# A change to a kernel

A Trainium2 kernel in raw Bass. Each change is traced through the code before it is run; then its result is given, and at the end why.

## The inputs

From the reference program:

~~~python
kernel_name = 'mk_recurrent_d1_jaxref_r4_b4a310'
~~~

The reference program's inputs, by name, type and shape:

~~~text
L0_attn_x: float32 [8, 512, 512]
L0_attn_Wq: float32 [512, 512]
L0_attn_Wk: float32 [512, 512]
L0_attn_Wv: float32 [512, 512]
L0_attn_Wo: float32 [512, 512]
L0_ffn_w_fc: float32 [2048, 512]
L0_ffn_w_proj: float32 [512, 2048]
~~~

## The kernel

This version passes the check below. Parts that the changes do not touch are left out, as marked.

~~~python
from contextlib import ExitStack
import concourse.bass as bass
from concourse import mybir
F32 = mybir.dt.float32
F16 = mybir.dt.float16
BF16 = mybir.dt.bfloat16
ALU = mybir.AluOpType
ACT = mybir.ActivationFunctionType
AX_X = mybir.AxisListType.X
P = 128
NB, S, D = 8, 512, 512
H, DK = 16, 32
NF = DK // 2
F = 4 * D
NT = S // P
ND = D // P
FC = F // P
HS = P // NF
GH = P // DK
NG = H // GH
KS = 3 * DK
SPLITS = 3
KM = KS + SPLITS
INV_GROW = 4096.0
ROPE_SHRINK = 1.0 / 16
LN_EPS, BIT_EPS = 1e-5, 1e-6
MASKED = -1e30
LIFT = 1.5 * 2 ** 23
KEY_COLS = [0, 512, 1024, 896]
PROBS = 1280
ROUNDS = [(i, h, 1) for i in (3, 2) for h in range(H)]
ROUNDS += [r for h in range(0, H, 4) for r in ((0, h, 4), (1, h, 2), (1, h + 2, 2))]
NR = len(ROUNDS)
SHORT = [r for r in range(NR) if ROUNDS[r][0] == 0]
LONG = [r for r in range(NR) if ROUNDS[r][0] > 0]
SUM_LAG = 2
UP_BANKS = (1, 0, 2)
NUB = len(UP_BANKS)
S_BANKS = (3, 4, 5, 2, 1)
NSB = len(S_BANKS)
UP_END = {UP_BANKS[f % NUB]: f + 1 for f in range(FC)}
EARLY = 3
SQ_SLOTS = (0, 1, 3)
NSQ = len(SQ_SLOTS)
RESIDUAL_AFTER = {8: 2, 11: 3}
STATS_AFTER = (5, 7, 9, 11)
FIRST_STATS_AFTER = (9, 10, 11, 12)
BIAS_DVE = 4
IN_BANK_1 = LONG.index(max(r for r in range(NR) if S_BANKS[r % NSB] == 1)) + 1
N_ABS = 8
DOWN_MATMULS = 2 * FC
DOWN_BESIDE_SCORES = (NT - 1) * DOWN_MATMULS
EXP_COLS = [sum(n * ((i + 1) * P + 412) if i else 940 for i, _, n in ROUNDS[:r + 1]) for r in range(NR)]
DOWN_LEAD = (0, 0, 11, 13, 16)
DOWN_AFTER_ROUND = [DOWN_LEAD[r] if r < NSB else DOWN_LEAD[-1] + (DOWN_BESIDE_SCORES - DOWN_LEAD[-1]) * EXP_COLS[r - NSB] // EXP_COLS[-1]
                    for r in range(NR)]
KEEP_DOWN = tuple(1 + min(r for r in range(NR) if DOWN_AFTER_ROUND[r] >= (t + 1) * DOWN_MATMULS) for t in range(2))
DOWN_BESIDE_EXP = 12
LAST_BANKS = (3, 4, 5, 0)
DOWN_PER_HEAD = 4
DOWN_BEFORE_MAXIMA = DOWN_BESIDE_SCORES + 8
X_BANKS = (3, 4, 5, 2)
def program(nc, x, w_q, w_k, w_v, w_o, w_fc, w_proj, rope_cos, rope_sin, out, norm_row):
    with ExitStack() as ctx:
        def sb(name, shape, dt):
            return ctx.enter_context(nc.sbuf_tensor(name, shape, dt))
        def sem(name):
            return ctx.enter_context(nc.semaphore(name))
        qkT = sb("qkT", [P, 2, 2, ND, 2, 2, P], F16)
        voT = sb("voT", [P, 2, 2, ND, D], F16)
# ... lines 71 to 107 left out
        ctxT = sb("ctxT", [P, 2, NG, S], F16)
# ... lines 109 to 135 left out
        banks = ctx.enter_context(nc.psum_tensor("banks", [P, 8, 512], F32))
# ... lines 137 to 158 left out
        v_ps, v_ready = sem("v_ps"), sem("v_ready")
        wo_ps, scaled_ready, result_ready = sem("wo_ps"), sem("scaled_ready"), sem("result_ready")
# ... lines 161 to 177 left out
        S_Q, S_K, S_V, S_O, INV, EXP_SCALE, SVO = 0, 1, 2, 3, 4, 8, 9
        G_FC, G_PROJ, INV_G, DIV, INV_DIV, BIT_EPS_G, HALF_GP, MINUS_LIFT = 10, 11, 12, 13, 15, 17, 18, 19
        def col(c):
            return scl[:, c:c + 1]
# ... lines 182 to 190 left out
        TURNS_AFTER_V = [[], [4], [5], [6, 7]]
        TURNS_AFTER_QK = [[8, 9], [10, 11], [], [], fu[0:2], fu[2:3], fu[3:4], fu[4:5]]
        TURNS_IN_UP = {0: fu[5:7], 1: fu[7:8], 2: fu[8:10], 3: fu[10:11], 4: fu[11:12], 6: fu[12:13], 7: fu[13:14], 8: fu[14:15], 9: fu[15:16]}
        MADE_AFTER_ROPE = [fu[0:2], fu[2:5], fu[5:8], fu[8:12]]
        MADE_AFTER_UP = {3: fu[12:13], 4: fu[13:14], 5: fu[14:15], 6: fu[15:16]}
        PROJ_SUMS_BEFORE_ROPE = [(), (0, 1, 2), (3, 4), ()]
        KEPT_BEFORE_ROPE = [[], fu[0:2], fu[2:5], []]
        KEPT_IN_UP = {0: fu[5:7], 1: fu[7:8], 2: fu[8:10], 3: fu[10:11], 4: fu[11:12], 6: fu[12:13], 7: fu[13:14], 8: fu[14:15], 9: fu[15:16]}
        OUT_TURNS_AFTER_QK = [[], ou[0:1], ou[1:2], ou[2:3], ou[3:4], [], [], []]
        OUT_KEPT_BEFORE_ROPE = [ou[0:1], ou[1:3], ou[3:4], []]
        def turn_bank(u):
            if u < 3:
                return (6, 7, 0)[u]
            if n_first <= u < n_first + n_tern:
                return 6 if u % 2 == n_first % 2 else 0 if u < n_first + 4 else 3
            return 6 + (u + 1) % 2
        def ring(u):
            return rings[u >= n_first][:, u % 4]
        def rounded_unit(u):
            return rounded[u // 2 % 2][:, u % 2, :]
        def raw_part(unit):
            if unit[0] == "fc":
                return raw_fc[:, unit[1]:unit[1] + 2, :].rearrange("p o d -> p (o d)")
            return raw_proj[:, unit[1], unit[2] * 512:(unit[2] + 2) * 512]
        block = ctx.enter_context(nc.Block())
        @block.sync
        def _(sp):
            def load_weight(raw, w, n):
                sp.dma_start(raw, w.rearrange("(c p) d -> p c d", p=P)).then_inc(w_dma[n], 16)
# ... lines 220 to 226 left out
            def load_resid(b, t):
                if t >= 2:
                    sp.wait_ge(result_ready, b * NT + t - 1)
                sp.dma_start(resid[:, t % 2, :], x[b].rearrange("(t p) d -> t p d", p=P)[t]).then_inc(resid_dma[t % 2], 16)
            def store_result(b):
                for t in range(NT):
                    sp.wait_ge(result_ready, b * NT + t + 1)
                    sp.dma_start(out[b].rearrange("(t p) d -> t p d", p=P)[t], result[:, t, :]).then_inc(out_dma, 16)
                    if t + 2 < NT:
                        load_resid(b, t + 2)
            def spread_norms(b, first=False):
                sp.wait_ge(ln_ready, b + 1)
                for t in range(NT):
                    sp.dma_start(norm_row[t * P:(t + 1) * P], norm_c[:, t:t + 1]).then_inc(row_dma, 16)
                sp.wait_ge(row_dma, b * NT * 16 + NT * 16)
                if not first:
                    sp.wait_ge(invT_ready, b)
                sp.dma_start(norm_rows, norm_row.partition_broadcast(P)).then_inc(rows_dma, 16)
            def body(b, first=False, last=False):
                if not first:
                    load_resid(b - 1, 0)
                    load_resid(b - 1, 1)
                    if b == 1:
                        sp.wait_ge(xT_ps, 2 * NT)
                        load_weight(raw_attn[3], w_o, 3)
                for pair in range(4):
                    stack, heads = (q_stack, k_stack)[pair // 2], slice(HS * (pair % 2), HS * (pair % 2 + 1))
                    if pair == 0 and not first:
                        sp.wait_ge(st_ps, b * H)
                    if pair % 2 == 0 and first:
                        sp.wait_ge(w_unit_ready, n_first + FC // 4 * (1 + pair // 2))
                    if pair == 2 and first:
                        for row in range(KS, KM):
                            sp.dma_start(k_stack[row:row + 1, :, :], ones16[0:H * S // P, :]).then_inc(ones_dma, 16)
                    sp.wait_ge(rot_lo_ready, b * 8 + 2 * pair + 2)
                    order = ((0, 0, 1), (0, 1, 0))[pair // 2]
                    for third, part in enumerate(order):
                        for half in range(2):
                            row = third * DK + half * NF
                            sp.dma_start(stack[row:row + NF, heads, :], split_buf[:, pair % 2, 2 * part + half, :]
                                         ).then_inc(stack_dma[pair % 2], 16)
                def load_next():
                    sp.dma_start(x_sb, x[b + 1].rearrange("(t p) d -> p t d", p=P)).then_inc(x_dma, 16)
                if not last:
                    load_next()
                if not first:
                    store_result(b - 1)
                sp.wait_ge(maxT_ready, b + 1)
                sp.dma_start(q_stack[KS:KM, :, :], maxT[:, :]).then_inc(max_dma, 16)
                if not last:
                    spread_norms(b + 1)
# ... lines 278 to 282 left out
            body(NB - 1, last=True)
            sp.wait_ge(sums_read, NB)
            sp.dma_start(xhat, x[NB - 1].rearrange("(t p) d -> p t d", p=P)).then_inc(last_x_dma, 16)
            for t in range(NT):
                if t == 0:
                    sp.wait_ge(result_ready, (NB - 1) * NT + 1)
                else:
                    sp.wait_ge(last_ready, t)
                sp.dma_start(out[NB - 1].rearrange("(t p) d -> t p d", p=P)[t], result[:, t, :]).then_inc(out_dma, 16)
            sp.wait_ge(out_dma, NB * NT * 16)
        @block.tensor
        def _(pe):
# ... lines 295 to 309 left out
            def spread_largest(k, m, bank):
                pe.wait_ge(w_max_ready, k + 1)
                pe.matmul(banks[:, bank, 0:P], w_all[:, m:m + 1].broadcast_to([P, P]), ident32[:], start=True, stop=True).then_inc(w_max_all, 1)
            def add_magnitudes(m):
                pe.wait_ge(w_abs_ready, m + 1)
                pe.matmul(banks[:, 5 * m, 0:1], ones32[:].broadcast_to([P, P]), w_all[:, 4 + m:5 + m], start=True, stop=True
                          ).then_inc(w_abs_all, 1)
            def ternary_row_sums():
                pe.wait_ge(w_kept, n_first + n_tern)
                for f in range(FC):
                    mm = pe.matmul(banks[:, 7, :], ones16[:], projT[:, f, :], start=(f == 0), stop=(f == FC - 1))
                mm.then_inc(rowsum_ps, 1)
            def three_products(out_ap, hi_lo, n, key):
                for c in range(n):
                    for k, (a, r) in enumerate(((0, 0), (0, 1), (1, 0))):
                        lhs, rhs = hi_lo(a, r, c)
                        mm = pe.matmul(out_ap, lhs, rhs, start=(c == 0 and k == 0), stop=(c == n - 1 and k == 2))
                return mm
            def out_projection(b):
                for t in range(NT):
                    if t == 0:
                        pe.wait_ge(ctx_lo, b * NG + NG)
                    if t >= 2:
                        pe.wait_ge(scaled_ready, b * NT + t - 1)
                    three_products(banks[:, 6 + t % 2, :],
                                   lambda a, r, c: (ctxT[:, a, c, t * P:(t + 1) * P], voT[:, 1, r, c, :]),
                                   NG, "o").then_inc(wo_ps, 1)
            def turn_tokens(b, t, first=False):
                if t == 0 and not first:
                    pe.wait_ge(probs_ready, b * H - 1)
                if t == 3 and not first:
                    pe.wait_ge(probs_ready, b * H)
                pe.wait_ge(xhat_ready, b * NT + t + 1)
                for c in range(ND):
                    mm = pe.transpose(banks[:, X_BANKS[t], c * P:(c + 1) * P], xhat[:, t, c * P:(c + 1) * P], ident32[:])
                mm.then_inc(xT_ps, 1)
            def last_out_products(b, t, groups):
                for c in groups:
                    for k, (a, r) in enumerate(((0, 0), (0, 1), (1, 0))):
                        mm = pe.matmul(banks[:, LAST_BANKS[t], :], ctxT[:, a, c, t * P:(t + 1) * P], voT[:, 1, r, c, :],
                                       start=(c == 0 and k == 0), stop=(c == NG - 1 and k == 2))
                return mm
            def last_out_projection(b):
                pe.wait_ge(ctx_lo, b * NG + NG - 1)
                for t in range(NT):
                    last_out_products(b, t, range(1 if t < NT - 1 else 0, NG - 1))
                pe.wait_ge(ctx_lo, b * NG + NG)
                for t in range(NT):
                    last_out_products(b, t, range(NG - 1, NG)).then_inc(wo_ps, 1)
            def body(b, first=False, last=False):
                for t in range(NT):
# ... lines 361 to 365 left out
                    if t >= 2:
                        pe.wait_ge(v_ready, b * NT + t - 1)
                    three_products(banks[:, t % 2, :],
                                   lambda a, r, c: (xT[:, a, c, t * P:(t + 1) * P], voT[:, 0, r, c, :]),
# ... lines 370 to 393 left out
                def score_round(r):
                    i, h0, n = ROUNDS[r]
                    if S_BANKS[r % NSB] in UP_BANKS and r < NSB:
                        pe.wait_ge(sq_ready, b * FC + UP_END[S_BANKS[r % NSB]])
                    if r == 0:
                        for s in stack_dma:
                            pe.wait_ge(s, (b + 1) * 192)
                        pe.wait_ge(rope_prod_ready, b * 16 + 16)
                    if r - NSB in LONG:
                        pe.wait_ge(sum_ready, b * len(LONG) + LONG.index(r - NSB) + 1)
                    if r - NSB in SHORT:
                        pe.wait_ge(short_summed, b * len(SHORT) + SHORT.index(r - NSB) + 1)
                    keys = (i + 1) * P
                    bank = banks[:, S_BANKS[r % NSB], 0:n * keys]
                    for k in range(n):
                        pe.matmul(bank[:, k * keys:(k + 1) * keys], q_stack[0:KS, h0 + k, i * P:(i + 1) * P],
                                  k_stack[0:KS, h0 + k, 0:keys], start=(k == 0), stop=False)
                    if n == 1:
                        diagonal, mask = bank[:, i * P:keys], mask_q[:]
                    else:
                        diagonal = bank.rearrange("p (h k) -> p h k", h=n)[:, :, i * P:keys]
                        mask = mask_q[:].unsqueeze(1).broadcast_to([P, n, P])
                    pe.matmul(diagonal, ident16[:], mask, start=False, stop=True).then_inc(s_ps, 1)
                for f in range(FC):
                    if f < 2:
                        pe.wait_ge(v_ready, b * NT + 3 + f)
                    elif f < NUB:
                        pe.wait_ge(rope_prod_ready, b * 16 + 12)
                    else:
                        pe.wait_ge(sq_ready, b * FC + f - NUB + 1)
                    if first:
                        pe.wait_ge(w_kept, n_first + max(f // 2 + 1, 4))
# ... lines 426 to 432 left out
                    if first and f == 0:
                        add_magnitudes(1)
                    if f >= FC - EARLY:
                        score_round(f - (FC - EARLY))
                def down():
                    for t in range(NT):
                        if t == 0:
                            if not first:
                                pe.wait_ge(scaled_ready, b * NT)
                            pe.wait_ge(sq_ready, b * FC + FC - 2)
                        if t == 1 and first:
                            pe.wait_ge(rowsum_kept, 1)
                        if t >= 2:
                            pe.wait_ge(down_kept, b * 2 + t - 1)
                        order = [(f, part) for f in range(FC) for part in range(2)]
                        if t == NT - 1:
                            order = [(f, part) for part in range(2) for f in range(FC)]
                        for f, part in order:
                            if t == 0 and part == 0:
                                pe.wait_ge(hid_lo_ready, b * FC + f + 1)
                            lhs = hid[:, part, f, t * P:(t + 1) * P]
                            ends = dict(start=(f == 0 and part == 0), stop=(f == FC - 1 and part == 1))
                            if t < NT - 1:
                                pe.matmul(banks[:, 0, t:t + 1], lhs, ones16[:, 0:1], **ends)
                            mm = pe.matmul(banks[:, 6 + t % 2, :], lhs, projT[:, f, :], **ends)
                            if ends["stop"]:
                                mm.then_inc(down_ps, 1)
                            yield
                if first:
                    ternary_row_sums()
                downs = down()
                given = 0
                for r in range(NR):
                    if r >= EARLY:
                        score_round(r)
                    while given < DOWN_AFTER_ROUND[r]:
                        next(downs)
                        given += 1
                while given < DOWN_BEFORE_MAXIMA:
                    next(downs)
                    given += 1
                pe.wait_ge(max_split, b + 1)
                pe.wait_ge(sum_ready, b * len(LONG) + IN_BANK_1)
                for i in range(NT):
                    mm = pe.transpose(banks16[0:SPLITS * H, 1, i * P:(i + 1) * P],
# ... lines 478 to 481 left out
                        pe.matmul(banks[:, 0, NT - 1:NT], hid[:, part, f, S - P:S], ones16[:, 0:1],
                                  start=(f == 0 and part == 0), stop=(f == FC - 1 and part == 1))
                pe.wait_ge(sq_added, b * (FC - 1) + FC - 1)
                for t in range(NT):
                    mm = pe.matmul(banks[:, 0, NT + t:NT + t + 1], sq_sum[:, t * P:(t + 1) * P], ones32[:], start=True, stop=True)
                mm.then_inc(sq_ps, 1)
                while given < NT * DOWN_MATMULS - DOWN_BESIDE_EXP:
                    next(downs)
                    given += 1
                pe.wait_ge(sum_ready, b * len(LONG) + len(LONG))
                pe.wait_ge(short_summed, b * len(SHORT) + len(SHORT))
                def scores(h):
                    if h == 0 and first:
# ... lines 495 to 507 left out
                def turn_inverses():
                    pe.wait_ge(inv_split, b + 1)
                    pe.wait_ge(centred, b * NT + NT - 1)
                    for i in range(NT):
                        mm = pe.transpose(banks16[0:SPLITS * H, 6, i * P:(i + 1) * P],
                                          inv_parts[:, i].rearrange("p s h -> p (s h)"), ident16[:])
                    mm.then_inc(invT_ps, 1)
                def weigh(g, j):
# ... lines 516 to 519 left out
                    if j == 0:
                        if g == 0:
                            pe.wait_ge(invT_ready, b + 1)
                        else:
                            pe.wait_ge(ctx_ready, b * NG + g)
                    if j == 1:
                        if g == 0:
                            pe.wait_ge(centred, b * NT + NT)
                        pe.matmul(banks[:, 7, :], selector[:, GH * g:GH * (g + 1), :].rearrange("p h d -> p (h d)"), invT,
                                  start=True, stop=True).then_inc(spread_ps, 1)
                    at, n = KEY_COLS[j], S - j * P
                    for k in range(GH):
# ... lines 532 to 537 left out
                for g in range(NG + 1):
                    for k in range(GH):
# ... lines 540 to 547 left out
                        if g == NG and k == 0 and last:
                            pe.wait_ge(probs_ready, b * H + H - 1)
                            pe.wait_ge(ctx_lo, b * NG + 1)
                            for t in range(NT - 1):
                                last_out_products(b, t, range(1))
# ... lines 553 to 572 left out
        def _(act):
# ... lines 574 to 595 left out
            def sum_magnitudes(k):
                width = F * D // P // N_ABS
                if k == 0:
                    act.wait_ge(w_dma[5], 16)
                else:
                    act.wait_ge(w_abs_part, k)
                nc.scalar.activation(magnitudes, raw_proj.rearrange("p c d -> p (c d)")[:, k * width:(k + 1) * width], ACT.Abs,
                                     accum_out=w_part[:, N_ABS + k:N_ABS + k + 1]).then_inc(w_abs_part, 1)
            def normalise(b, t):
                act.wait_ge(ln_ready, b + 1)
                nc.scalar.activation(xhat[:, t, :], x_sb[:, t, :], ACT.Identity, scale=ln[:, 6, t:t + 1],
                                     bias=ln[:, 7, t:t + 1]).then_inc(xhat_ready, 1)
            def split_tokens(b):
                for t in range(NT):
                    act.wait_ge(xT_ps, b * NT + t + 1)
                    nc.scalar.copy(xT[:, 0, :, t * P:(t + 1) * P],
                                   banks[:, X_BANKS[t], :].rearrange("p (c n) -> p c n", c=ND)).then_inc(xhi_ready, 1)
# ... lines 613 to 617 left out
            def body(b, first=False, last=False):
                for t in range(NT):
                    act.wait_ge(v_ps, b * NT + t + 1)
                    nc.scalar.activation(v_sb[:, t, :], banks[:, t % 2, :], ACT.Copy, scale=norm_c[:, t:t + 1]).then_inc(v_ready, 1)
                    for u in TURNS_AFTER_V[t] if first else []:
                        keep_weights(u)
                for u in range(2 * ND, 3 * ND) if first else []:
                    keep_weights(u)
                def split_rotated(pair):
                    for half in range(2):
                        act.wait_ge(rope_sum_ready, b * 8 + 2 * pair + half + 1)
                        if half == 0 and pair >= 2:
                            act.wait_ge(stack_dma[pair % 2], b * 192 + 96)
                        if half == 0 and pair == 0 and not first:
                            act.wait_ge(ctx_lo, b * NG)
                        nc.scalar.copy(split_buf[:, pair % 2, half, :], rope_sum[:, pair % 2, half, :]).then_inc(rot_hi_ready, 1)
                for pair in range(3 if first else 4):
# ... lines 635 to 645 left out
                def square(f):
                    act.wait_ge(hid_lo_ready, b * FC + f + 1)
                    if b == 1 and f == 0:
                        act.wait_ge(w_unit_ready, n_units)
                    if f > NSQ:
                        act.wait_ge(sq_added, b * (FC - 1) + f - NSQ)
                    dst = sq_sum[:] if f == 0 else squares[f % NSQ]
                    nc.scalar.activation(dst, banks[:, UP_BANKS[f % NUB], :], ACT.Square, scale=col(INV_G)).then_inc(sq_ready, 1)
# ... lines 654 to 668 left out
                for r, (i, h0, n) in enumerate(ROUNDS):
                    keys = (i + 1) * P
                    if r in SHORT:
                        act.wait_ge(shifted, b * len(SHORT) + SHORT.index(r) + 1)
                        block = banks[:, S_BANKS[r % NSB], 0:n * keys]
                        nc.scalar.activation(block, block, ACT.Exp, scale=col(EXP_SCALE)).then_inc(short_exp, 1)
                    else:
                        if r < BIAS_DVE:
                            act.wait_ge(exp_bias_dve, b * BIAS_DVE + r + 1)
                        else:
                            act.wait_ge(exp_bias_ready, b * (len(LONG) - BIAS_DVE) + LONG.index(r) - BIAS_DVE + 1)
                        for k in range(n):
                            block = banks[:, S_BANKS[r % NSB], k * keys:(k + 1) * keys]
                            mm = nc.scalar.activation(block, block, ACT.Exp, scale=col(EXP_SCALE),
                                                      bias=exp_bias[:, i, h0 + k:h0 + k + 1],
                                                      accum_out=row_sum[:, i, h0 + k:h0 + k + 1])
                        mm.then_inc(sum_ready, 1)
                    if r in KEEP_DOWN:
                        t = KEEP_DOWN.index(r)
                        act.wait_ge(down_ps, b * NT + t + 1)
                        nc.scalar.copy(gate[:, t, :], banks[:, 6 + t % 2, :]).then_inc(down_kept, 1)
                def split_context(g):
                    act.wait_ge(ctx_ready, b * NG + g + 1)
                    nc.scalar.copy(ctxT[:, 0, g, :], ctx_f32[:, g % 2, :]).then_inc(ctx_hi, 1)
                for h in range(H):
                    g = h // GH
# ... lines 695 to 697 left out
                    if h % GH == 0 and g >= 2:
                        act.wait_ge(pv_ps, b * NG + g - 1)
                    nc.scalar.activation(probs[:, g % 2, h % GH, :], st_region[(h + 1) % 2][:, 0:PROBS], ACT.Exp,
                                         scale=col(EXP_SCALE)).then_inc(probs_ready, 1)
# ... lines 702 to 716 left out
        def _(dve):
            def largest(m):
                dve.wait_ge(w_dma[m], 16)
                nc.vector.tensor_reduce(w_all[:, m:m + 1], raw_attn[m].rearrange("p c d -> p (c d)"), AX_X, ALU.max,
                                        apply_absolute_value=True).then_inc(w_max_ready, 1)
            def attn_step(k, ins):
                ins.then_inc(attn_scl_step, 1)
                dve.wait_ge(attn_scl_step, k)
            def split_weights(u):
                _, m, o = units[u]
                if 4 <= u:
                    dve.wait_ge(w_turned, u - 3)
                nc.vector.tensor_scalar(ring(u)[:, 0, :], raw_attn[m][:, o, :], col(INV + m), None, ALU.mult).then_inc(w_hi_ready, 1)
                dve.wait_ge(w_hi_ready, u + 1 if u < n_first else u + 1 - n_tern)
                nc.vector.scalar_tensor_tensor(ring(u)[:, 1, :], raw_attn[m][:, o, :], col(INV + m), ring(u)[:, 0, :],
                                               ALU.mult, ALU.subtract).then_inc(w_unit_ready, 1)
            def total_magnitudes(m):
                if m == 0:
                    dve.wait_ge(w_abs_dve, N_ABS)
                else:
                    dve.wait_ge(w_abs_part, N_ABS)
                nc.vector.tensor_reduce(w_all[:, 4 + m:5 + m], w_part[:, N_ABS * m:N_ABS * (m + 1)], AX_X, ALU.add).then_inc(w_abs_ready, 1)
            def ffn_scales(m):
                def step(k, ins):
                    ins.then_inc(ffn_scl_step, 1)
                    dve.wait_ge(ffn_scl_step, 4 * m + k)
# ... lines 743 to 753 left out
            def round_weights(u):
                k, m = u - n_first, int(units[u][0] == "proj")
                if k >= 4:
                    dve.wait_ge(w_turned, u - 3)
                nc.vector.tensor_scalar(rounded_unit(u), raw_part(units[u]), col(INV_DIV + m), LIFT,
                                        ALU.mult, ALU.add).then_inc(w_unit_ready, 1)
            def scale_of(k, m, bank, floor):
                at = 3 * k + (k == 3)
                dve.wait_ge(w_max_all, k + 1)
                attn_step(at + 1, nc.vector.tensor_reduce(col(m), banks[:, bank, 0:P], AX_X, ALU.max))
                attn_step(at + 2, nc.vector.tensor_scalar(col(m), col(m), floor, None, ALU.max))
                attn_step(at + 3, nc.vector.reciprocal(col(INV + m), col(m)))
            def out_weights():
                largest(3)
                scale_of(3, 3, 6, 1e-30)
                attn_step(14, nc.vector.tensor_tensor(col(SVO), col(S_V), col(S_O), ALU.mult))
                nc.vector.tensor_scalar(gate_scale[:, 1, :], gate_scale[:, 0, :], col(SVO), None, ALU.mult).then_inc(ffn_step, 1)
                dve.wait_ge(ffn_step, 7)
                for u in ou:
                    split_weights(u)
            def absolute_sum(k):
                width = F * D // P // N_ABS
                nc.vector.tensor_reduce(w_part[:, k:k + 1], raw_fc.rearrange("p c d -> p (c d)")[:, k * width:(k + 1) * width],
                                        AX_X, ALU.add, apply_absolute_value=True).then_inc(w_abs_dve, 1)
            def first_weights():
                nc.vector.memset(col(MINUS_LIFT), -LIFT)
# ... lines 780 to 803 left out
            def token_statistics(b, t):
                if t == 0:
                    dve.wait_ge(x_dma, b * 16 + 16)
                nc.vector.bn_stats(bn[:, t, :], x_sb[:, t, :]).then_inc(bn_ready, 1)
            def join_statistics(b):
                dve.wait_ge(bn_ready, b * NT + NT)
                for t in range(NT):
                    nc.vector.bn_aggr(mean_var[:, t, :], bn[:, t, :]).then_inc(mv_ready, 1)
            def statistics(b):
                for t in range(NT):
                    token_statistics(b, t)
                join_statistics(b)
            def split_parts(parts, value, factor, ready, count, done):
                def step(k, ins):
                    ins.then_inc(ready, 1)
                    dve.wait_ge(ready, count + k)
                step(1, nc.vector.tensor_scalar(parts[:, :, 0, :], value, factor, None, ALU.mult))
                step(2, nc.vector.scalar_tensor_tensor(part_rest[:], value, factor, parts[:, :, 0, :], ALU.mult, ALU.subtract))
                step(3, nc.vector.tensor_copy(parts[:, :, 1, :], part_rest[:]))
                nc.vector.tensor_tensor(parts[:, :, 2, :], part_rest[:], parts[:, :, 1, :], ALU.subtract).then_inc(done, 1)
            def scale_by_gate(b, sums, final=False):
                dve.wait_ge(rope_sum_ready, sums)
                if final:
                    dve.wait_ge(gate_ready, b * NT + NT)
                for t in range(NT):
                    dve.wait_ge(wo_ps, b * NT + t + 1)
                    nc.vector.scalar_tensor_tensor(result[:, t, :], banks[:, LAST_BANKS[t] if final else 6 + t % 2, :],
                                                   gate_scale[:, 1, t:t + 1], gate[:, t, :], ALU.mult, ALU.mult).then_inc(scaled_ready, 1)
                    if final and t:
                        dve.wait_ge(last_x_dma, 16)
                        dve.wait_ge(scaled_ready, b * NT + t + 1)
                        nc.vector.tensor_tensor(result[:, t, :], result[:, t, :], xhat[:, t, :], ALU.add).then_inc(last_ready, 1)
            def normalise(b):
                dve.wait_ge(ln_ready, b + 1)
                for t in range(NT):
                    nc.vector.tensor_scalar(xhat[:, t, :], x_sb[:, t, :], ln[:, 6, t:t + 1], ln[:, 7, t:t + 1],
                                            ALU.mult, ALU.add).then_inc(xhat_ready, 1)
            def split_tokens(b):
                for t in range(NT):
                    dve.wait_ge(xhi_ready, b * NT + t + 1)
                    tile = xT[:, :, :, t * P:(t + 1) * P]
                    nc.vector.tensor_tensor(tile[:, 1], banks[:, X_BANKS[t], :].rearrange("p (c n) -> p c n", c=ND), tile[:, 0],
                                            ALU.subtract).then_inc(xlo_ready, 1)
            def rope_rows(b):
                dve.wait_ge(rows_dma, b * 16 + 16)
                for k in (1, 0):
                    nc.vector.tensor_tensor(rope_row[:, k, :], norm_rows, rope_tab[:, k, :], ALU.mult).then_inc(rope_row_ready, 1)
            def body(b, first=False, last=False):
# ... lines 852 to 871 left out
                    if pair == 3 and first:
                        total_magnitudes(1)
                        ffn_scales(1)
                    for u in MADE_AFTER_ROPE[pair] if first else []:
                        round_weights(u)
                if not first:
                    scale_by_gate(b - 1, b * 8 + 8)
                def scores_of(r):
                    i, h0, n = ROUNDS[r]
                    return banks[:, S_BANKS[r % NSB], 0:n * (i + 1) * P].rearrange("p (h k) -> p h k", h=n)
                def maxima(r):
                    i, h0, n = ROUNDS[r]
                    dve.wait_ge(s_ps, b * NR + r + 1)
                    nc.vector.tensor_reduce(row_max[:, i, h0:h0 + n], scores_of(r), AX_X, ALU.max).then_inc(max_ready, 1)
                    if 1 <= r <= BIAS_DVE:
                        bi, bh, bn_ = ROUNDS[r - 1]
                        dve.wait_ge(max_ready, b * NR + r)
                        nc.vector.tensor_scalar(exp_bias[:, bi, bh:bh + bn_], row_max[:, bi, bh:bh + bn_], col(EXP_SCALE), -1.0,
                                                ALU.mult, ALU.mult).then_inc(exp_bias_dve, 1)
                    if r in SHORT:
                        dve.wait_ge(max_ready, b * NR + r + 1)
                        nc.vector.tensor_tensor(scores_of(r), scores_of(r),
                                                row_max[:, i, h0:h0 + n].unsqueeze(2).broadcast_to([P, n, P]),
                                                ALU.subtract).then_inc(shifted, 1)
                    if r - SUM_LAG in SHORT:
                        i, h0, n = ROUNDS[r - SUM_LAG]
                        dve.wait_ge(short_exp, b * len(SHORT) + SHORT.index(r - SUM_LAG) + 1)
                        nc.vector.tensor_reduce(row_sum[:, i, h0:h0 + n], scores_of(r - SUM_LAG), AX_X, ALU.add).then_inc(short_summed, 1)
                for f in range(FC):
# ... lines 901 to 910 left out
                    stats_after = FIRST_STATS_AFTER if first else STATS_AFTER
                    if f in stats_after and not last:
                        token_statistics(b + 1, stats_after.index(f))
                    if f == FC - EARLY - 1 and not last:
                        join_statistics(b + 1)
                    if f >= FC - EARLY:
                        maxima(f - (FC - EARLY))
                for r in range(EARLY, NR):
                    maxima(r)
                dve.wait_ge(max_ready, b * NR + NR)
                split_parts(max_parts, row_max[:], -1.0, max_step, b * 3, max_split)
                if not first:
                    dve.wait_ge(max_dma, b * 16)
                dve.wait_ge(maxT_ps, b + 1)
                nc.vector.tensor_copy(maxT[:, :], banks16[0:SPLITS * H, 1, 0:S]).then_inc(maxT_ready, 1)
                mean, ex2 = ffn[:, 0, :], ffn[:, 1, :]
# ... lines 927 to 933 left out
                def step(k, ins):
                    ins.then_inc(ffn_step, 1)
                    dve.wait_ge(ffn_step, b * n_step + k)
# ... lines 937 to 963 left out
                def finish_context(g):
                    if g >= 2:
                        dve.wait_ge(ctx_lo, b * NG + g - 1)
                    if g >= 1:
                        dve.wait_ge(ctx_ready, b * NG + g)
                    dve.wait_ge(spread_ps, b * NG + g + 1)
                    nc.vector.tensor_copy(inv_spread, banks[:, 7, :]).then_inc(spread_kept, 1)
                    dve.wait_ge(spread_kept, b * NG + g + 1)
                    dve.wait_ge(pv_ps, b * NG + g + 1)
                    nc.vector.tensor_tensor(ctx_f32[:, g % 2, :], banks[:, 6, :], inv_spread, ALU.mult).then_inc(ctx_ready, 1)
                def finish_gate(t):
                    dve.wait_ge(tanh_ready, b * NT + t + 1)
                    nc.vector.scalar_tensor_tensor(gate[:, t, :], tanh_sb[:, t, :], 1.0, gate[:, t, :],
                                                   ALU.add, ALU.mult).then_inc(gate_ready, 1)
# ... lines 978 to 985 left out
                    finish_gate(t)
            first_weights()
            body(0, first=True)
            for b in range(1, NB - 1):
                body(b)
            body(NB - 1, last=True)
            scale_by_gate(NB - 1, NB * 8, final=True)
        @block.gpsimd
        def _(pool):
            nc.gpsimd.memset(ones32[:], 1.0)
            nc.gpsimd.memset(ones16[:], 1.0)
            nc.gpsimd.memset(ident16[:], 0.0)
            nc.gpsimd.memset(ident32[:], 0.0)
# ... lines 999 to 1010 left out
            LN_STEPS = 9
            def normalise(b, first=False):
                mean, var = mean_var[:, :, 0], mean_var[:, :, 1]
                a1, r1, sq, v2, a2, r2, rr, shift = (ln[:, k, :] for k in range(8))
                def step(k, ins):
                    ins.then_inc(ln_step, 1)
                    pool.wait_ge(ln_step, b * LN_STEPS + 1 + k)
                pool.wait_ge(mv_ready, b * NT + NT)
                if not first:
                    pool.wait_ge(v_ready, b * NT)
                    pool.wait_ge(rows_dma, b * 16)
                step(1, nc.gpsimd.tensor_scalar(a1, var, LN_EPS, None, ALU.add))
                step(2, nc.gpsimd.tensor_tensor(r1, a1, minus_half[:], ALU.pow))
                step(3, nc.gpsimd.tensor_tensor(sq, r1, r1, ALU.mult))
                step(4, nc.gpsimd.tensor_tensor(v2, sq, var, ALU.mult))
                step(5, nc.gpsimd.tensor_scalar(a2, v2, BIT_EPS, None, ALU.add))
                step(6, nc.gpsimd.tensor_tensor(r2, a2, minus_half[:], ALU.pow))
                step(7, nc.gpsimd.tensor_tensor(rr, r1, r2, ALU.mult))
                step(8, nc.gpsimd.tensor_tensor(shift, mean, rr, ALU.mult))
                step(9, nc.gpsimd.tensor_tensor(norm_c[:], a2, r2, ALU.mult))
                nc.gpsimd.tensor_scalar(shift, shift, -1.0, None, ALU.mult).then_inc(ln_ready, 1)
            def add_x(b, t):
                pool.wait_ge(resid_dma[t % 2], b * 32 + 16 * (t // 2) + 16)
                pool.wait_ge(scaled_ready, b * NT + t + 1)
                nc.gpsimd.tensor_tensor(result[:, t, :], result[:, t, :], resid[:, t % 2, :], ALU.add).then_inc(result_ready, 1)
            def body(b, first=False, last=False):
                for pair in range(4):
                    for half in range(2):
                        pool.wait_ge(rot_hi_ready, b * 8 + 2 * pair + half + 1)
                        nc.gpsimd.tensor_tensor(split_buf[:, pair % 2, 2 + half, :], rope_sum[:, pair % 2, half, :],
                                                split_buf[:, pair % 2, half, :], ALU.subtract).then_inc(rot_lo_ready, 1)
                if not first:
                    for t in range(2):
                        add_x(b - 1, t)
                for f in range(1, FC):
                    pool.wait_ge(sq_ready, b * FC + f + 1)
                    if f >= 2:
                        pool.wait_ge(sq_added, b * (FC - 1) + f - 1)
                    nc.gpsimd.tensor_tensor(sq_sum[:], sq_sum[:], squares[f % NSQ], ALU.add).then_inc(sq_added, 1)
                    if f in RESIDUAL_AFTER and not first:
                        add_x(b - 1, RESIDUAL_AFTER[f])
                for r in LONG[BIAS_DVE:]:
                    i, h0, n = ROUNDS[r]
                    pool.wait_ge(max_ready, b * NR + r + 1)
                    nc.gpsimd.tensor_scalar(exp_bias[:, i, h0:h0 + n], row_max[:, i, h0:h0 + n], col(EXP_SCALE), -1.0, ALU.mult, ALU.mult
                                            ).then_inc(exp_bias_ready, 1)
                if not last:
                    normalise(b + 1)
                pool.wait_ge(var_ready, b + 1)
                nc.gpsimd.tensor_tensor(ffn[:, 8, :], ffn[:, 5, :], minus_half[:], ALU.pow).then_inc(rstd_ready, 1)
                def mask(g, heads=range(GH)):
                    for k in heads:
                        pool.wait_ge(probs_ready, b * H + GH * g + k + 1)
                        head = probs[:, g % 2, k, :]
                        for blocks in (head[:, 0:1024].rearrange("p (j c) -> p j c", c=512)[:, :, 0:P],
                                       head[:, KEY_COLS[3]:KEY_COLS[3] + 2 * P].rearrange("p (j c) -> p j c", c=P)):
                            nc.gpsimd.affine_select(blocks, blocks, [[0, 2], [1, P]], ALU.is_ge, 0.0, base=0,
                                                    channel_multiplier=-1).then_inc(probs_masked, 1)
                def split_context(g):
                    pool.wait_ge(ctx_hi, b * NG + g + 1)
                    nc.gpsimd.tensor_tensor(ctxT[:, 1, g, :], ctx_f32[:, g % 2, :], ctxT[:, 0, g, :], ALU.subtract).then_inc(ctx_lo, 1)
                mask(0)
                mask(1)
                for g in range(2, NG):
                    mask(g, range(GH // 2))
                    split_context(g - 2)
                    mask(g, range(GH // 2, GH))
                for g in range(NG - 2, NG):
                    split_context(g)
# ... lines 1080 to 1084 left out
            pool.wait_ge(last_x_dma, 16)
            pool.wait_ge(scaled_ready, (NB - 1) * NT + 1)
            nc.gpsimd.tensor_tensor(result[:, 0, :], result[:, 0, :], xhat[:, 0, :], ALU.add).then_inc(result_ready, 1)
_INS = ["L0_attn_x", "L0_attn_Wq", "L0_attn_Wk", "L0_attn_Wv", "L0_attn_Wo", "L0_ffn_w_fc", "L0_ffn_w_proj"]
def rope_tables():
    import numpy as np
    inv_freq = np.exp(np.float32(-np.log(10000.0)) * np.arange(0, DK, 2, dtype=np.float32) / np.float32(DK))
    angle = np.arange(S, dtype=np.float32)[None, :] * np.repeat(inv_freq.astype(np.float32), HS)[:, None]
    return [np.ascontiguousarray(f(angle).astype(np.float32) * np.float32(ROPE_SHRINK)) for f in (np.cos, np.sin)]
def kernel(**inputs):
# ... lines 1095 to 1102 left out
    for name, a in named:
        arrays[f"in_{name}_dram"] = a
        args.append(nc.dram_tensor(f"in_{name}_dram", a.shape, _mybir.dt.from_np(a.dtype), kind="ExternalInput").ap())
    args.append(nc.dram_tensor("out_0_dram", (NB, S, D), F32, kind="ExternalOutput").ap())
    args.append(nc.dram_tensor("norm_row", (S,), F32, kind="Internal").ap())
# ... lines 1108 to 1111 left out
~~~

## The check

Each version is built for the chip and then run in the instruction-level simulator with its race detector on. The run must end, and the outputs must be finite and agree with the reference within bounds. A version can fail by a data race, a semaphore race, a deadlock, NaN or inf, wrong values, a read of memory that it has not written, or a refusal by the build. The simulator fills memory that was never written with NaN and refuses most reads of bytes that still belong to an earlier tile.

## Change 1, to the kernel above

~~~diff
--- before.py
+++ after.py
@@ -1,3 +1,4 @@
+import itertools
 from contextlib import ExitStack
 import concourse.bass as bass
 from concourse import mybir
@@ -42,7 +43,9 @@
 EARLY = 3
 SQ_SLOTS = (0, 1, 3)
 NSQ = len(SQ_SLOTS)
-RESIDUAL_AFTER = {8: 2, 11: 3}
+OUT_MATMULS = 3 * D // P
+OUT_EARLY = 2
+OUT_BESIDE_SCORES = (NT - OUT_EARLY) * OUT_MATMULS
 STATS_AFTER = (5, 7, 9, 11)
 FIRST_STATS_AFTER = (9, 10, 11, 12)
 BIAS_DVE = 4
@@ -52,9 +55,16 @@
 DOWN_BESIDE_SCORES = (NT - 1) * DOWN_MATMULS
 EXP_COLS = [sum(n * ((i + 1) * P + 412) if i else 940 for i, _, n in ROUNDS[:r + 1]) for r in range(NR)]
 DOWN_LEAD = (0, 0, 11, 13, 16)
-DOWN_AFTER_ROUND = [DOWN_LEAD[r] if r < NSB else DOWN_LEAD[-1] + (DOWN_BESIDE_SCORES - DOWN_LEAD[-1]) * EXP_COLS[r - NSB] // EXP_COLS[-1]
-                    for r in range(NR)]
-KEEP_DOWN = tuple(1 + min(r for r in range(NR) if DOWN_AFTER_ROUND[r] >= (t + 1) * DOWN_MATMULS) for t in range(2))
+def given_after_rounds(total):
+    return [DOWN_LEAD[r] if r < NSB else DOWN_LEAD[-1] + (total - DOWN_LEAD[-1]) * EXP_COLS[r - NSB] // EXP_COLS[-1] for r in range(NR)]
+def round_behind(given, matmuls):
+    return 1 + min(r for r in range(NR) if given[r] >= matmuls)
+FIRST_GIVEN = given_after_rounds(DOWN_BESIDE_SCORES)
+GIVEN = given_after_rounds(OUT_BESIDE_SCORES + DOWN_BESIDE_SCORES)
+FIRST_KEEP_DOWN = tuple(round_behind(FIRST_GIVEN, (t + 1) * DOWN_MATMULS) for t in range(2))
+KEEP_DOWN = tuple(round_behind(GIVEN, OUT_BESIDE_SCORES + (t + 1) * DOWN_MATMULS) for t in range(2))
+SCALED_AFTER = {round_behind(GIVEN, (t + 1 - OUT_EARLY) * OUT_MATMULS): t for t in range(OUT_EARLY, NT)}
+RESIDUAL_AFTER = {r + 2: t for r, t in SCALED_AFTER.items()}
 DOWN_BESIDE_EXP = 12
 LAST_BANKS = (3, 4, 5, 0)
 DOWN_PER_HEAD = 4
@@ -326,14 +336,22 @@
                         mm = pe.matmul(out_ap, lhs, rhs, start=(c == 0 and k == 0), stop=(c == n - 1 and k == 2))
                 return mm
             def out_projection(b):
-                for t in range(NT):
+                for t in range(OUT_EARLY):
                     if t == 0:
                         pe.wait_ge(ctx_lo, b * NG + NG)
-                    if t >= 2:
-                        pe.wait_ge(scaled_ready, b * NT + t - 1)
                     three_products(banks[:, 6 + t % 2, :],
                                    lambda a, r, c: (ctxT[:, a, c, t * P:(t + 1) * P], voT[:, 1, r, c, :]),
                                    NG, "o").then_inc(wo_ps, 1)
+            def late_out_projection(b):
+                for t in range(OUT_EARLY, NT):
+                    pe.wait_ge(scaled_ready, b * NT + t - 1)
+                    for c in range(NG):
+                        for k, (a, r) in enumerate(((0, 0), (0, 1), (1, 0))):
+                            mm = pe.matmul(banks[:, 6 + t % 2, :], ctxT[:, a, c, t * P:(t + 1) * P], voT[:, 1, r, c, :],
+                                           start=(c == 0 and k == 0), stop=(c == NG - 1 and k == 2))
+                            if c == NG - 1 and k == 2:
+                                mm.then_inc(wo_ps, 1)
+                            yield
             def turn_tokens(b, t, first=False):
                 if t == 0 and not first:
                     pe.wait_ge(probs_ready, b * H - 1)
@@ -436,9 +454,9 @@
                         score_round(f - (FC - EARLY))
                 def down():
                     for t in range(NT):
+                        if t < 2 and not first:
+                            pe.wait_ge(scaled_ready, b * NT - 1 + t)
                         if t == 0:
-                            if not first:
-                                pe.wait_ge(scaled_ready, b * NT)
                             pe.wait_ge(sq_ready, b * FC + FC - 2)
                         if t == 1 and first:
                             pe.wait_ge(rowsum_kept, 1)
@@ -460,15 +478,17 @@
                             yield
                 if first:
                     ternary_row_sums()
-                downs = down()
+                downs = itertools.chain(() if first else late_out_projection(b - 1), down())
+                ahead = 0 if first else OUT_BESIDE_SCORES
+                given_after = FIRST_GIVEN if first else GIVEN
                 given = 0
                 for r in range(NR):
                     if r >= EARLY:
                         score_round(r)
-                    while given < DOWN_AFTER_ROUND[r]:
+                    while given < given_after[r]:
                         next(downs)
                         given += 1
-                while given < DOWN_BEFORE_MAXIMA:
+                while given < ahead + DOWN_BEFORE_MAXIMA:
                     next(downs)
                     given += 1
                 pe.wait_ge(max_split, b + 1)
@@ -485,7 +505,7 @@
                 for t in range(NT):
                     mm = pe.matmul(banks[:, 0, NT + t:NT + t + 1], sq_sum[:, t * P:(t + 1) * P], ones32[:], start=True, stop=True)
                 mm.then_inc(sq_ps, 1)
-                while given < NT * DOWN_MATMULS - DOWN_BESIDE_EXP:
+                while given < ahead + NT * DOWN_MATMULS - DOWN_BESIDE_EXP:
                     next(downs)
                     given += 1
                 pe.wait_ge(sum_ready, b * len(LONG) + len(LONG))
@@ -683,8 +703,9 @@
                                                       bias=exp_bias[:, i, h0 + k:h0 + k + 1],
                                                       accum_out=row_sum[:, i, h0 + k:h0 + k + 1])
                         mm.then_inc(sum_ready, 1)
-                    if r in KEEP_DOWN:
-                        t = KEEP_DOWN.index(r)
+                    kept_down = FIRST_KEEP_DOWN if first else KEEP_DOWN
+                    if r in kept_down:
+                        t = kept_down.index(r)
                         act.wait_ge(down_ps, b * NT + t + 1)
                         nc.scalar.copy(gate[:, t, :], banks[:, 6 + t % 2, :]).then_inc(down_kept, 1)
                 def split_context(g):
@@ -821,11 +842,11 @@
                 step(2, nc.vector.scalar_tensor_tensor(part_rest[:], value, factor, parts[:, :, 0, :], ALU.mult, ALU.subtract))
                 step(3, nc.vector.tensor_copy(parts[:, :, 1, :], part_rest[:]))
                 nc.vector.tensor_tensor(parts[:, :, 2, :], part_rest[:], parts[:, :, 1, :], ALU.subtract).then_inc(done, 1)
-            def scale_by_gate(b, sums, final=False):
+            def scale_by_gate(b, sums, tiles, final=False):
                 dve.wait_ge(rope_sum_ready, sums)
                 if final:
                     dve.wait_ge(gate_ready, b * NT + NT)
-                for t in range(NT):
+                for t in tiles:
                     dve.wait_ge(wo_ps, b * NT + t + 1)
                     nc.vector.scalar_tensor_tensor(result[:, t, :], banks[:, LAST_BANKS[t] if final else 6 + t % 2, :],
                                                    gate_scale[:, 1, t:t + 1], gate[:, t, :], ALU.mult, ALU.mult).then_inc(scaled_ready, 1)
@@ -875,7 +896,7 @@
                     for u in MADE_AFTER_ROPE[pair] if first else []:
                         round_weights(u)
                 if not first:
-                    scale_by_gate(b - 1, b * 8 + 8)
+                    scale_by_gate(b - 1, b * 8 + 8, range(OUT_EARLY))
                 def scores_of(r):
                     i, h0, n = ROUNDS[r]
                     return banks[:, S_BANKS[r % NSB], 0:n * (i + 1) * P].rearrange("p (h k) -> p h k", h=n)
@@ -917,6 +938,8 @@
                         maxima(f - (FC - EARLY))
                 for r in range(EARLY, NR):
                     maxima(r)
+                    if r in SCALED_AFTER and not first:
+                        scale_by_gate(b - 1, b * 8 + 8, (SCALED_AFTER[r],))
                 dve.wait_ge(max_ready, b * NR + NR)
                 split_parts(max_parts, row_max[:], -1.0, max_step, b * 3, max_split)
                 if not first:
@@ -989,7 +1012,7 @@
             for b in range(1, NB - 1):
                 body(b)
             body(NB - 1, last=True)
-            scale_by_gate(NB - 1, NB * 8, final=True)
+            scale_by_gate(NB - 1, NB * 8, range(NT), final=True)
         @block.gpsimd
         def _(pool):
             nc.gpsimd.memset(ones32[:], 1.0)
@@ -1047,13 +1070,13 @@
                     if f >= 2:
                         pool.wait_ge(sq_added, b * (FC - 1) + f - 1)
                     nc.gpsimd.tensor_tensor(sq_sum[:], sq_sum[:], squares[f % NSQ], ALU.add).then_inc(sq_added, 1)
-                    if f in RESIDUAL_AFTER and not first:
-                        add_x(b - 1, RESIDUAL_AFTER[f])
                 for r in LONG[BIAS_DVE:]:
                     i, h0, n = ROUNDS[r]
                     pool.wait_ge(max_ready, b * NR + r + 1)
                     nc.gpsimd.tensor_scalar(exp_bias[:, i, h0:h0 + n], row_max[:, i, h0:h0 + n], col(EXP_SCALE), -1.0, ALU.mult, ALU.mult
                                             ).then_inc(exp_bias_ready, 1)
+                    if r in RESIDUAL_AFTER and not first:
+                        add_x(b - 1, RESIDUAL_AFTER[r])
                 if not last:
                     normalise(b + 1)
                 pool.wait_ge(var_ready, b + 1)
~~~

### Trace

1. The hunks in order.
- `import itertools`.
- `RESIDUAL_AFTER` leaves; `OUT_MATMULS`, `OUT_EARLY = 2` and `OUT_BESIDE_SCORES` arrive.
- `given_after_rounds`, `round_behind`, `FIRST_GIVEN`, `GIVEN`, two keep tuples, `SCALED_AFTER` and a new `RESIDUAL_AFTER` keyed by round.
- PE: `out_projection` does tiles 0 and 1; generator `late_out_projection` does tiles 2 and 3 in banks 6 and 7, touching `ctxT`, `voT`, `scaled_ready`, `wo_ps`.
- PE: `down` waits on `scaled_ready` separately for t = 0 and t = 1.
- PE: `downs` chains the two generators; the counts gain `ahead`.
- ACT: the keep rounds depend on `first`; they write `gate`.
- DVE: `scale_by_gate` takes `tiles`; tiles 2 and 3 run between maxima.
- Pool: `add_x` for tiles 2 and 3 moves from the squares loop to the exp-bias loop.

2. Constants. D = 512 gives `OUT_MATMULS` 12 and `OUT_BESIDE_SCORES` 24. FC = 16 gives `DOWN_MATMULS` 32 and `DOWN_BESIDE_SCORES` 96, so `GIVEN` has total 120. `ROUNDS` has 32 single-head rounds, then 12 more: NR = 44, SHORT = 32, 35, 38, 41. The exp columns are 924 each for 16 rounds, 796 each for 16, then 940, 1336, 1336 four times: 41968 in all. `GIVEN` is 0, 0, 11, 13, 16, then 16 + 104·E[r-5]//41968: r = 5 gives 18, r = 7 gives 22, r = 8 gives 25, r = 43 gives 104.

3. Do the derived rounds exist in the loops that test them? Twelve is reached at r = 3 and 24 at r = 8, so `SCALED_AFTER` = {4: 2, 9: 3} and `RESIDUAL_AFTER` = {6: 2, 11: 3}. DVE tests `for r in range(EARLY, NR)`, with 4 and 9 inside. Pool tests `for r in LONG[BIAS_DVE:]`, which begins 4, 5, 6. For KEEP_DOWN, 56 is reached at r = 22 and 88 at r = 38 (89), so the tuple is (23, 39), both below NR. Every tile is scaled and added exactly once, and down tiles 0 and 1 are kept exactly once. `FIRST_GIVEN` equals the old list, so body 0 keeps its schedule.

4. Banks 6 and 7, late products. Tile 2 waits `pe.wait_ge(scaled_ready, b * NT + t - 1)`, which is +1: tile 0 has been read out of bank 6. Tile 3 waits for +2: tile 1 is out of bank 7. `start` is set only at c = 0, k = 0, and each group has its bank alone until `stop`, so the zero region that the Trainium skill describes for a first matmul clears nobody else's bits. Down t = 0 then writes bank 6 after `scaled_ready` reaches b·NT-1, which is tile 2 of batch b-1; down t = 1 writes bank 7 after b·NT, tile 3. Down t = 2 and t = 3 still wait on `down_kept`. Each reuse of a bank sits behind the read it must follow.

5. Can PE and DVE block each other at tile 2? PE issues 11 late matmuls at r = 2; their wait is met by DVE's early `scale_by_gate(b - 1, b * 8 + 8, range(OUT_EARLY))`, which precedes the up loop and needs only the first two `wo_ps`. At r = 3 PE issues `score_round(3)`, then the twelfth matmul with its `wo_ps`. DVE runs `maxima(4)`, needing `score_round(4)`, then waits for that `wo_ps`, already issued. `score_round(4)` waits only for ACT squares of its UP bank. `score_round(5)` waits for `sum_ready` of round 0, whose bias DVE made in `maxima(1)`. No cycle.

6. Tile 3? The 24th matmul is at r = 8, after `score_round(8)`, which waits for the exp of round 3; its bias comes from `maxima(4)`, before DVE's tile 2 wait. The 25th is the first of down t = 0 and needs tile 2 scaled, which needs `maxima(4)` and the r = 3 `wo_ps`. DVE reaches tile 3 after `maxima(9)`; `score_round(9)` needs the exp of round 4, whose bias Pool makes before its `add_x` at r = 6. Down t = 1 begins at the 57th matmul, near r = 23, and needs tile 3 scaled after `maxima(9)`. This chain moves forward too.

7. Pool and SP. `add_x(b-1, 2)` waits for `scaled_ready` +3 (DVE after `maxima(4)`) and for the second `resid` load. SP issues that load in `store_result` after `result_ready` of tile 0, and Pool adds tiles 0 and 1 before the squares loop. SP then waits for tiles 2 and 3, which Pool gives at r = 6 and r = 11, before SP's `maxT_ready` wait. The stack DMAs that scores need are issued before `store_result`. Exp biases beyond round 6 wait on tile 2, which depends on no later round. The loads of `resid` in the next body still follow all four `result_ready` of this one.

8. ACT keeps. At r = 23 ACT waits for `down_ps` b·NT+1; PE finishes that group at r = 22, where `score_round(22)` needs only round 17. At r = 39 the second group was finished at r = 38. The 89th matmul, first of down t = 2, is at r = 38 and waits for `down_kept` from r = 23. Down t = 3 waits for the r = 39 keep, and starts after the round loop at item 121, with all scores issued. No cycle appears.

9. Does a late reader of `gate` meet a new value? ACT writes `gate[:, 0]` after down t = 0, behind tile 2 scaled, hence tile 0 scaled; `gate[:, 1]` follows the b·NT wait. Tiles 2 and 3 of `gate` get new contents from later down groups, which follow the same wait on PE. `gate_scale` is read by DVE before the later steps of that body, which stand behind `dve.wait_ge(maxT_ps, b + 1)`, a count that PE raises after its b·NT wait.

10. `ctxT` is read later now. The new writer, `nc.scalar.copy(ctxT[:, 0, g, :]...`, waits `ctx_ready`, which DVE gives after `pv_ps`, which PE gives after all late products; the skill says that matmuls complete in program order. Pool's half waits `ctx_hi`. So overwrite follows read by semaphores.

11. `result[:, 2]` and `result[:, 3]` are rewritten later than before, and their stores also issue later. The ordering of an older store with DVE's write is not in the printed part of `body`; any such wait concerns the previous batch's stores, issued in the previous body before `maxT_ready`. The moved writes come later in DVE's program, so an earlier wait still covers them. The last use, in the final scaling, rests on unprinted lines.

12. Does the generator run dry or leave items? `ahead + DOWN_BEFORE_MAXIMA` = 128 of 152; the next loop reaches 24 + 128 - 12 = 140, leaving 12 as before. The tail consumption is left out. The bank 0 column groups for t = 0..2 end at item 120, before the t = 3 column matmuls, as in the old order.

13. Weighing. Bank reuse, semaphore counts, generator counts and cross-engine cycles all close on printed lines. The riskiest new access is down t = 0 writing bank 6 with tile 3 still unscaled; it closes by `pe.wait_ge(scaled_ready, b * NT - 1 + t)`. What remains is the unprinted ordering of result stores and the tail use of `downs`. The forecast is a pass.

Verdict before the run: it passes the check (chance of passing: 86 in 100).

### Result

The version failed with a data race.

~~~text
PsumBankConflict: PSUM bank conflict (core 0): PE WRITE(banks) and the earlier Activation READ(banks) both use PSUM bank 1, partitions 0-31, and nothing orders them: the earlier instruction is Activation instruction #329 and engine PE is only synchronized with Activation instructions through #328.
Prior Instruction I-9347 : ACT Activation wait:S[v_ps]>=12 out=[dt.float32@v_sb_set+1536:[[2048, 128], [1, 512]]] in=[dt.float32@banks_set+512:[[4096, 128], [1, 512]], 0, dt.float32@norm_c_set+3:[[4, 128], [1, 1]], 0] func=ActivationFunctionType.Copy  update:S[v_ready]++1
Current Instruction I-2969 :  PE Matmult wait:S[v_ready]>=11 out=[dt.float32@banks_set+512:[[4096, 128], [1, 512]]] in=[dt.float16@xT_set:[[4096, 128], [1, 512]], dt.float16@fcT_set:[[8192, 128], [1, 128]]] start_tensor_calc=True stop_tensor_calc=False tile_size=(128, 128) tile_position=(0, 0) 
~~~

## Trying a fix

The current instruction is the PE matmul: an up product writing bank 1 after `v_ready`>=11. The prior one, ACT's copy of `v_sb` tile 3, waits `v_ps`>=12 and reads bank 1. In `b * NT + 3 + f`, 11 is b = 2, f = 0, and `UP_BANKS[0]` is 1. Value tile t uses bank `t % 2`, so bank 1 is last read by tile 3, counted as 12; 11 covers only tile 2 in bank 0. The short count was likely hidden by `out_projection`: its `scaled_ready` waits put PE behind DVE's rope work, which follows ACT's later copies through left-out lines. The change moved them into `late_out_projection`, after the up loop. PE must await all NT copies before f = 0. Raising this count cures it without returning the moved waits; f = 1 already asks for 4.

~~~diff
--- before.py
+++ after.py
@@ -435,5 +435,5 @@
                 for f in range(FC):
                     if f < 2:
-                        pe.wait_ge(v_ready, b * NT + 3 + f)
+                        pe.wait_ge(v_ready, b * NT + NT)
                     elif f < NUB:
                         pe.wait_ge(rope_prod_ready, b * 16 + 12)
~~~

For b = 2 the wait becomes 12, the increment carried by the very ACT read that the message names, so bank 1 is free before f = 0 writes it. The read of bank 0 by tile 2 comes earlier and is covered too. No deadlock is added: f = 1 needed the same count, and ACT's copies need no up product. Another ordering lost with the moved waits, or the unprinted order of result stores, could still show. Chance of passing: 83 in 100.

The patched version passed the check.

The run confirms that the higher count clears the message and that no second fault shows; the patched version was not run on a chip. It cures the fault: f = 0 now waits for the read of the bank that it writes. For f = 1 the count is the same as before. Both parts of the moved projection stay. What hid the short count is a guess at left-out lines, marked likely, and the run does not test it.

## Why change 1 failed

A matmul that reuses a PSUM bank must be ordered after the last reader of that bank in the quadrants it writes, for example by a wait for that reader's count or by a chain of other waits. The two counts were crossed against `UP_BANKS`, in a line older than the change. Its protection likely came through DVE's rope work, which follows ACT's `split_rotated` through left-out lines. On a chip, the Trainium skill's PSUM page says that such an overlap raises `PSUM_COLLISION` and corrupts reads; whether it would occur was not run.

The trace in hindsight. No step visited the up loop's own waits after two `scaled_ready` waits left `out_projection`. Step 1 noted the shorter loop but not that `if t >= 2: pe.wait_ge(scaled_ready, b * NT + t - 1)` had gone from that place in PE's program.

Step 4 followed only banks 6 and 7. Its closing claim "Each reuse of a bank sits behind the read it must follow" stands under that heading; for bank 1, which no step traced, it would be false. The printed code was enough to see the short count: `UP_BANKS = (1, 0, 2)`, the V copy from `banks[:, t % 2, :]`, and `pe.wait_ge(v_ready, b * NT + 3 + f)`. That no wait in the left-out lines still covered it, only the run shows.

Step 13's claim that bank reuse closes on printed lines is therefore false, and it ranked the wrong access as riskiest. The round numbers and generator totals in steps 2, 3 and 12 hold.

To carry over. When a change moves a wait later on an engine's queue, recheck each access between its old and new place that must follow another engine's access, PSUM bank by bank and buffer by buffer, against the waits that still order it. For a reused bank, compare those waits with the last reader's count.
